# Start-up of the first two token tiles rearranged across the Scalar, Vector, GpSimd, Tensor and Sync engines, with the activation-ready counts renumbered

A Trainium2 kernel in raw Bass, reviewed for correctness before it was run.

## The reference

~~~python
import numpy as np
import jax
import jax.numpy as jnp
def _softmax(x, axis=-1):
    return jax.nn.softmax(x, axis=axis)
def _gelu(x):
    return jax.nn.gelu(x, approximate=True)
def _silu(x):
    return jax.nn.silu(x)
def _sigmoid(x):
    return jax.nn.sigmoid(x)
def _layernorm(x, axis=-1, eps=1e-05):
    m = jnp.mean(x, axis=axis, keepdims=True)
    v = jnp.var(x, axis=axis, keepdims=True)
    return (x - m) / jnp.sqrt(v + eps)
def _scatter_add(tgt, idx, src, axis=0):
    return tgt.at[idx].add(src)
def _segment_sum(src, seg, n):
    return jax.ops.segment_sum(src, seg, n)
kernel_name = 'mk_cond_seq_d1_seqx_r4_389f8b'
def setup_inputs(seed: int=0):
    np.random.seed(seed)
    _w = jnp.asarray
    def _rec_inputs():
        import jax
        import jax.numpy as jnp
        _rk = jax.random.key(seed)
        x = -0.0003929 + 0.9999 * jax.random.normal(jax.random.fold_in(_rk, 1), (32, 256, 256), jnp.float32)
        _lenS = 256 - jax.random.randint(jax.random.fold_in(_rk, 7), (32,), 0, max(1, 256 // 4) + 1, jnp.int32)
        _lenS2 = 256 - jax.random.randint(jax.random.fold_in(_rk, 8), (32,), 0, max(1, 256 // 4) + 1, jnp.int32)
        cond_256 = -0.0209273 + 1.04763 * jax.random.normal(jax.random.fold_in(_rk, 11), (32, 64), jnp.float32)
        return (x, cond_256)
    x, cond_256 = _rec_inputs()
    def _L0_cond_setup():
        import jax, jax.numpy as jnp
        import numpy as np
        EPS = 1e-06
        def act_quant(x):
            scale = 127.0 / jnp.clip(jnp.max(jnp.abs(x), axis=-1, keepdims=True), 1e-05, None)
            return jnp.clip(jnp.round(x * scale), -128.0, 127.0) / scale
        def weight_quant(w):
            scale = 1.0 / jnp.clip(jnp.mean(jnp.abs(w)), 1e-05, None)
            return jnp.clip(jnp.round(w * scale), -1.0, 1.0) / scale
        key = jax.random.key(seed)
        k0, k1, k2, k3, k4 = jax.random.split(key, 5)
        B, S, D, FF, C = (4, 1024, 256, 1024, 64)
        return {'x': jax.random.normal(k0, (B, S, D), jnp.float32), 'cond': jax.random.normal(k1, (B, C), jnp.float32), 'norm_w': jax.random.normal(k2, (D, C), jnp.float32) * 0.02, 'up_w': jax.random.normal(k3, (2 * FF, D), jnp.float32) * 0.02, 'down_w': jax.random.normal(k4, (D, FF), jnp.float32) * 0.02}
    _L0_cond_all = _L0_cond_setup()
    _L0_cond_in = {k: v for k, v in _L0_cond_all.items() if k in ('norm_w', 'up_w', 'down_w')}
    del _L0_cond_all
    return {'x': x, 'cond_256': cond_256, 'L0_cond_norm_w': _L0_cond_in['norm_w'], 'L0_cond_up_w': _L0_cond_in['up_w'], 'L0_cond_down_w': _L0_cond_in['down_w']}
def reference(x, cond_256, L0_cond_norm_w, L0_cond_up_w, L0_cond_down_w):
    import jax
    import jax.numpy as jnp
    def _L0_cond_ref(x, cond, norm_w, up_w, down_w):
        import jax, jax.numpy as jnp
        import numpy as np
        EPS = 1e-06
        def act_quant(x):
            scale = 127.0 / jnp.clip(jnp.max(jnp.abs(x), axis=-1, keepdims=True), 1e-05, None)
            return jnp.clip(jnp.round(x * scale), -128.0, 127.0) / scale
        def weight_quant(w):
            scale = 1.0 / jnp.clip(jnp.mean(jnp.abs(w)), 1e-05, None)
            return jnp.clip(jnp.round(w * scale), -1.0, 1.0) / scale
        scale = cond @ norm_w.T + 1.0
        ms = jnp.mean(x * x, axis=-1, keepdims=True)
        h = x * (scale[:, None, :] * jax.lax.rsqrt(ms + EPS))
        u = h @ up_w.T
        val, gate = jnp.split(u, 2, axis=-1)
        h = val * jax.nn.gelu(gate, approximate=False)
        hq = h + jax.lax.stop_gradient(act_quant(h) - h)
        wq = down_w + jax.lax.stop_gradient(weight_quant(down_w) - down_w)
        y = hq @ wq.T
        return y + x
    x = _L0_cond_ref(x, cond_256, L0_cond_norm_w, L0_cond_up_w, L0_cond_down_w)
    return x
_drawn_inputs = setup_inputs
def setup_inputs(seed=0):
    import zlib
    import numpy as np
    out = dict(_drawn_inputs(seed))
    spreads = {}
    factors = {'cond_256': 8.0, 'L0_cond_norm_w': 8.0}
    for name, (base, spread) in spreads.items():
        noise = np.random.default_rng([zlib.crc32(name.encode()), seed]).standard_normal(out[name].shape)
        drawn = base * np.exp(spread * noise) if base else spread * noise
        out[name] = jnp.asarray(drawn.astype(out[name].dtype))
    for name, factor in factors.items():
        out[name] = (out[name] * factor).astype(out[name].dtype)
    return out
~~~

## The kernel before

This version passed the check below.

~~~python
from contextlib import ExitStack
import concourse.bass as bass
from concourse import mybir
P = 128
def build(nc, x, x_t, cond_norm, up_w_t, down_w_t, out):
    fp32, fp32r, bf16, i16 = mybir.dt.float32, mybir.dt.float32r, mybir.dt.bfloat16, mybir.dt.int16
    ALU, ACT, AX = mybir.AluOpType, mybir.ActivationFunctionType, mybir.AxisListType
    B, _, _, D = x.shape
    D = x.shape[3]
    TPB = x.shape[2]
    C = cond_norm.shape[0]
    KD = D // P
    NP = up_w_t.shape[0]
    W = up_w_t.shape[4]
    FF = NP * W
    KF = FF // P
    TILES = B * TPB
    UNIT = 4
    UNITS = TILES // UNIT
    RMS_EPS = 1e-6
    CLIP = 1e-5
    ROUND = 1.5 * 2.0 ** 23
    ctx = ExitStack()
    with ctx:
        def sb(name, shape, dt):
            return ctx.enter_context(nc.sbuf_tensor(name, shape, dt))
        def ps(name, shape, dt):
            return ctx.enter_context(nc.psum_tensor(name, shape, dt))
        def sem(name):
            return ctx.enter_context(nc.semaphore(name))
        up_raw = sb("up_raw", [P, NP * 2, KD, W], fp32)
        up_hi = sb("up_hi", [P, NP * 2, KD, W], fp32r)
        up_lo = sb("up_lo", [P, NP * 2, KD, W], fp32r)
        down_raw = sb("down_raw", [P, KF, D], fp32)
        down_tmp = sb("down_tmp", [P, KF, D], fp32)
        down_t = sb("down_t", [P, KF, D], bf16)
        cond_norm_sb = sb("cond_norm_sb", [C, B + D], fp32)
        warm = sb("warm", [P, 256], bf16)
        scale_t = sb("scale_t", [P, KD, B], fp32)
        ones = sb("ones", [P, P], fp32)
        ident = sb("ident", [P, P], bf16)
        minus_half = sb("minus_half", [P, 1], fp32)
        rms_eps = sb("rms_eps", [P, 1], fp32)
        abs_sum = sb("abs_sum", [P, 1], fp32)
        mean_abs = sb("mean_abs", [P, 1], fp32)
        down_scale = sb("down_scale", [P, 1], fp32)
        x_all = sb("x_all", [P, B, TPB, D], fp32)
        xt_in = [sb(f"xt_in{i}", [P, KD, TPB, P], fp32) for i in range(2)]
        scaled = [sb(f"scaled{i}", [P, KD, P], fp32) for i in range(2)]
        a_hi = [sb(f"a_hi{i}", [P, KD, P], fp32r) for i in range(UNIT)]
        a_lo = [sb(f"a_lo{i}", [P, KD, P], fp32r) for i in range(UNIT)]
        squares = [sb(f"squares{i}", [P, D], fp32) for i in range(2)]
        mean_sq = sb("mean_sq", [P, UNIT], fp32)
        mean_sq_eps = sb("mean_sq_eps", [P, UNIT], fp32)
        rstd = sb("rstd", [P, UNIT], fp32)
        gelu = [sb(f"gelu{i}", [P, W], fp32) for i in range(NP)]
        h = [sb(f"h{i}", [P, FF], fp32) for i in range(2)]
        h_max = sb("h_max", [P, UNIT], fp32)
        last_max = sb("last_max", [P, 3], fp32)
        q_step = sb("q_step", [P, UNIT], fp32)
        q_scale = sb("q_scale", [P, UNIT], fp32)
        y_scale = sb("y_scale", [P, 2 * UNIT], fp32)
        q_rounded = [sb(f"q_rounded{i}", [P, FF], fp32) for i in range(2)]
        q = [sb(f"q{i}", [P, FF], bf16) for i in range(2)]
        q_t = [sb(f"q_t{i}", [P, KF, P], bf16) for i in range(2 * UNIT)]
        y_sb = [sb(f"y_sb{i}", [P, TPB, D], fp32) for i in range(4)]
        p_gate = [ps(f"p_gate{i}", [P, W], fp32) for i in range(NP)]
        p_val = [ps(f"p_val{i}", [P, W], fp32) for i in range(NP)]
        p_y = [ps(f"p_y{i}", [P, 512], fp32) for i in range(4)]
        scale_bank = [p_y[0], p_y[3]]
        TAIL = TILES - UNIT - 3
        p_tail = [p_y[1], p_y[2], p_y[3], p_y[0], p_gate[0], p_val[0]]
        p_last = [p_gate[1][:, :].bitcast(bf16), p_val[1][:, :].bitcast(bf16)]
        HALF = FF // 2
        LAST_AT = TILES - 2
        COLS = D // 2
        last_bank = [p_y[1], p_y[2]]
        def y_bank(u, j):
            static = isinstance(u, int) and UNIT * u + j >= TAIL
            return p_tail[UNIT * u + j - TAIL] if static else p_y[j % 2]
        up_in = [sem(f"up_in{i}") for i in range(NP * 2 * KD)]
        down_in = sem("down_in")
        cond_norm_in = sem("cond_norm_in")
        warm_ready = sem("warm_ready")
        xt_landed = [sem(f"xt_landed{i}") for i in range(2)]
        x_landed = [sem(f"x_landed{i}") for i in range(2)]
        stored = [sem(f"stored{i}") for i in range(4)]
        consts_ready = sem("consts_ready")
        ident_ready = sem("ident_ready")
        pool_step = sem("pool_step")
        dve_step = sem("dve_step")
        last_step = sem("last_step")
        last_rounded = sem("last_rounded")
        last_q = [sem(f"last_q{i}") for i in range(2)]
        last_qt = [sem(f"last_qt{i}") for i in range(2)]
        last_qt_ready = [sem(f"last_qt_ready{i}") for i in range(2)]
        scale_done = sem("scale_done")
        scale_ready = sem("scale_ready")
        up_hi_ready = sem("up_hi_ready")
        up_lo_ready = sem("up_lo_ready")
        abs_ready = sem("abs_ready")
        total_done = sem("total_done")
        ternary_step = sem("ternary_step")
        down_ready = sem("down_ready")
        y_scale_ready = sem("y_scale_ready")
        first_a_ready = sem("first_a_ready")
        a_ready = sem("a_ready")
        a_hi_ready = sem("a_hi_ready")
        squares_done = sem("squares_done")
        rstd_ready = sem("rstd_ready")
        gate_done = sem("gate_done")
        val_done = sem("val_done")
        gelu_done = sem("gelu_done")
        h_done = sem("h_done")
        q_rounded_ready = sem("q_rounded_ready")
        q_ready = sem("q_ready")
        qt_landed = [sem(f"qt_landed{i}") for i in range(2 * UNIT)]
        y_done = sem("y_done")
        y_ready = sem("y_ready")
        def slot(u, j):
            return (j + UNIT, 1) if isinstance(u, int) and u == UNITS - 1 else (j, u + 1)
        def downs_at(j, first, last):
            if first or j % TPB:
                return 0
            return TPB if not last else int(j == 0)
        def early(t, c):
            return t + TPB * c
        def y_slot(u, i):
            return i + 2 if isinstance(u, int) and u == UNITS - 1 else i
        def units(eng, body, last=None):
            body(0, True)
            with eng.Fori(1, UNITS) as u:
                body(u, False)
        block = ctx.enter_context(nc.Block())
        @block.sync
        def _(sp):
            def load_xt(u, i):
                sp.dma_start(xt_in[i][:, :, :, :].rearrange("p k j q -> p (k j q)"),
                             x_t[bass.ds(2 * u + i, 1)].rearrange("b p k j q -> p (b k j q)")).then_inc(xt_landed[i], 16)
            def load_x(u, i):
                b = 2 * u + i
                sp.dma_start(x_all[:, bass.ds(b, 1), :, :],
                             x[bass.ds(b, 1)].rearrange("b p j d -> p b j d")).then_inc(x_landed[i], 16)
            def store(u, i):
                b = 2 * u + i
                n = y_slot(u, i)
                sp.wait_ge(y_ready, UNIT * u + TPB * i + TPB)
                sp.dma_start(out[bass.ds(b, 1)].rearrange("b p j d -> p b j d"),
                             y_sb[n][:, :, :].rearrange("p (b j) d -> p b j d", b=1)).then_inc(stored[n], 16)
            tiles = sp.alloc_register("tiles")
            def transpose(u, j):
                count = UNIT * u + j + 1
                if not isinstance(u, int):
                    sp.reg_mov(tiles, count)
                    count = tiles
                sp.wait_ge(q_ready, 1)
                sp.wait_ge(q_ready, count)
                n, _ = slot(u, j)
                sp.dma_start_transpose(q_t[n][:, :, :], q[j % 2][:, :]).then_inc(qt_landed[n], 16)
            def load_up(c, k):
                sp.dma_start(up_raw[:, c, k, :], up_w_t[c // 2, c % 2, :, k, :]).then_inc(up_in[c * KD + k], 16)
            load_up(0, 0)
            load_xt(0, 0)
            load_up(0, 1)
            load_up(1, 0)
            load_up(1, 1)
            load_x(0, 0)
            for c in (2, 3):
                for k in range(KD):
                    load_up(c, k)
            load_xt(0, 1)
            sp.dma_start(down_raw[:, :, :], down_w_t).then_inc(down_in, 16)
            load_x(0, 1)
            def unit(u, first, last):
                for j in range(UNIT):
                    i = j // TPB
                    if j >= 1:
                        transpose(u, j - 1)
                    elif not first:
                        transpose(u - 1, UNIT - 1)
                    if j % TPB == 0 and not first and not last:
                        store(u - 1, i)
                    if j % TPB == TPB - 1 and not last:
                        if first and j == 1:
                            sp.wait_ge(first_a_ready, 1)
                        sp.wait_ge(a_ready, UNIT * u + j)
                        sp.wait_ge(squares_done, UNIT * u + j)
                        load_xt(u + 1, i)
                        load_x(u + 1, i)
            unit(0, True, False)
            with sp.Fori(1, UNITS - 1) as u:
                unit(u, False, False)
            unit(UNITS - 1, False, True)
            store(UNITS - 2, 0)
            store(UNITS - 2, 1)
            store(UNITS - 1, 0)
            sp.wait_ge(y_ready, TILES - 1)
            sp.dma_start(out[B - 1, :, 0, :], y_sb[3][:, 0, :]).then_inc(stored[3], 16)
            sp.wait_ge(y_ready, TILES + 1)
            sp.dma_start(out[B - 1, :, 1, COLS:D], y_sb[3][:, 1, COLS:D]).then_inc(stored[3], 16)
            for i in range(2):
                sp.wait_ge(stored[i], 16 * UNITS)
            sp.wait_ge(stored[2], 16)
            sp.wait_ge(stored[3], 16 * 3)
        @block.gpsimd
        def _(pool):
            pool.dma_start(cond_norm_sb[:, :], cond_norm).then_inc(cond_norm_in, 16)
            pool.memset(ones[:, :], 1.0).then_inc(consts_ready, 1)
            pool.memset(minus_half[:, :], -0.5).then_inc(pool_step, 1)
            pool.memset(rms_eps[:, :], RMS_EPS).then_inc(pool_step, 1)
            pool.memset(ident[:, :], 0.0).then_inc(pool_step, 1)
            pool.wait_ge(pool_step, 3)
            pool.affine_select(out=ident[:, :], in_=ident[:, :], compare_op=ALU.not_equal, fill=1.0, base=0,
                               pattern=[[-1, P]], channel_multiplier=1).then_inc(ident_ready, 1)
            pool.wait_ge(scale_ready, KD)
            BEFORE, PER_TILE = 3 + 2 + 2, 3
            def mean(t, j):
                pool.wait_ge(squares_done, t + 1)
                pool.tensor_tensor(mean_sq_eps[:, j:j + 1], mean_sq[:, j:j + 1], rms_eps[:, :],
                                   ALU.add).then_inc(pool_step, 1)
            def root(j, step):
                pool.wait_ge(pool_step, step)
                pool.tensor_tensor(rstd[:, j:j + 1], mean_sq_eps[:, j:j + 1], minus_half[:, :],
                                   ALU.pow).then_inc(rstd_ready, 1)
            def product(u, j):
                i, half = j // TPB, j % TPB
                scale = scale_t[:, :, bass.ds(2 * u + i, 1)].to_broadcast([P, KD, P])
                pool.tensor_tensor(scaled[j % 2][:, :, :], xt_in[i][:, :, half, :], scale,
                                   ALU.mult).then_inc(pool_step, 1)
                pool.tensor_tensor(a_hi[j][:, :, :], xt_in[i][:, :, half, :], scale,
                                   ALU.mult).then_inc(pool_step, 1)
            def low_part(j, step):
                pool.wait_ge(pool_step, step)
                pool.tensor_tensor(a_lo[j][:, :, :], scaled[j % 2][:, :, :], a_hi[j][:, :, :].bitcast(fp32),
                                   ALU.subtract).then_inc(a_ready, 1)
            pool.wait_ge(xt_landed[0], 16)
            product(0, 1)
            low_part(1, 5)
            mean(0, 0)
            root(0, 6)
            mean(1, 1)
            root(1, 7)
            for j in range(TPB, UNIT):
                if j % TPB == 0:
                    pool.wait_ge(xt_landed[j // TPB], 16)
                product(0, j)
                low_part(j, BEFORE + PER_TILE * (j - 2) + 2)
                mean(j, j)
                root(j, BEFORE + PER_TILE * (j - 2) + 3)
            with pool.Fori(1, UNITS) as u:
                for j in range(UNIT):
                    t = UNIT * u + j
                    step = BEFORE + PER_TILE * (t - 2)
                    if j % TPB == 0:
                        pool.wait_ge(xt_landed[j // TPB], 16 * (u + 1))
                    pool.wait_ge(val_done, NP * (t - 2))
                    mean(t, j)
                    product(u, j)
                    low_part(j, step + 3)
                    root(j, step + 3)
        @block.scalar
        def _(act):
            def square(u, j, first=False):
                if not (first and j < 2):
                    act.wait_ge(squares_done, UNIT * u + j - 1)
                i = j // TPB
                if j % TPB == 0:
                    act.wait_ge(x_landed[i], 16 * (u + 1))
                b = 2 * u + i
                act.activation(squares[j % 2][:, :], x_all[:, bass.ds(b, 1), j % TPB, :].rearrange("p b d -> p (b d)"), ACT.Square,
                               scale=D ** -0.5, accum_out=mean_sq[:, j:j + 1]).then_inc(squares_done, 1)
            def integers(u, j, first):
                t = UNIT * u + j
                act.wait_ge(q_rounded_ready, t + 1)
                if not (first and j < 2):
                    before = (u, j - 2) if j >= 2 else (u - 1, j - 2 + UNIT)
                    n, count = slot(*before)
                    act.wait_ge(qt_landed[n], 16 * count)
                act.activation(q[j % 2][:, :], q_rounded[j % 2][:, :], ACT.Copy, bias=-ROUND).then_inc(q_ready, 1)
            def high_part(c, k):
                act.wait_ge(up_in[c * KD + k], 16)
                act.activation(up_hi[:, c, k, :], up_raw[:, c, k, :], ACT.Copy).then_inc(up_hi_ready, 1)
            def early_gelu(t, c):
                n = early(t, c)
                act.wait_ge(rstd_ready, t + 1)
                act.wait_ge(gate_done, n + 1)
                if c:
                    act.wait_ge(h_done, n - 1)
                act.activation(gelu[t][:, :], p_gate[t][:, :], ACT.Gelu,
                               scale=rstd[:, t:t + 1]).then_inc(gelu_done, 1)
            act.preload_act_table(ACT.Gelu)
            for c in range(2):
                for k in range(KD):
                    high_part(c, k)
            square(0, 0, True)
            square(0, 1, True)
            high_part(2, 0)
            early_gelu(0, 0)
            high_part(2, 1)
            high_part(3, 0)
            high_part(3, 1)
            early_gelu(1, 0)
            early_gelu(0, 1)
            act.wait_ge(down_in, 16)
            act.activation(down_tmp[:, :, :], down_raw[:, :, :], ACT.Abs, accum_out=abs_sum[:, :]).then_inc(abs_ready, 1)
            square(0, 2)
            early_gelu(1, 1)
            integers(0, 0, True)
            square(0, 3)
            def unit(u, first, last=False):
                for j in range(TPB if first else 0, UNIT):
                    t = UNIT * u + j
                    act.wait_ge(rstd_ready, t + 1)
                    for c in range(NP):
                        act.wait_ge(gate_done, NP * t + c + 1)
                        act.wait_ge(h_done, NP * (t - 1) + c + 1)
                        act.activation(gelu[c][:, :], p_gate[c][:, :], ACT.Gelu,
                                       scale=rstd[:, j:j + 1]).then_inc(gelu_done, 1)
                        if c == 0 and j >= 1:
                            integers(u, j - 1, first)
                        elif c == 0:
                            integers(u - 1, UNIT - 1, False)
                    if first and j == TPB:
                        act.wait_ge(ternary_step, 4)
                        act.activation(down_t[:, :, :], down_tmp[:, :, :], ACT.Copy, bias=-ROUND).then_inc(down_ready, 1)
                    if j + 2 < UNIT:
                        square(u, j + 2)
                    elif not last:
                        square(u + 1, j + 2 - UNIT)
            unit(0, True)
            with act.Fori(1, UNITS - 1) as u:
                unit(u, False)
            unit(UNITS - 1, False, last=True)
            act.wait_ge(last_rounded, 1)
            n, count = slot(UNITS - 1, UNIT - 3)
            act.wait_ge(qt_landed[n], 16 * count)
            act.activation(q[1][:, 0:HALF], q_rounded[1][:, 0:HALF], ACT.Copy, bias=-ROUND).then_inc(last_q[0], 1)
            act.wait_ge(last_qt[0], 1)
            act.activation(q_t[-1][:, 0:KF // 2, :], p_last[0][:, 0:HALF].rearrange("p (k t) -> p k t", t=P),
                           ACT.Copy).then_inc(last_qt_ready[0], 1)
            act.wait_ge(y_ready, TILES)
            act.dma_start(out[B - 1, :, 1, 0:COLS], y_sb[3][:, 1, 0:COLS]).then_inc(stored[3], 16)
        @block.vector
        def _(dve):
            nc.vector.memset(warm[:, :], 1.0).then_inc(warm_ready, 1)
            for i in range(2):
                dve.sem_inc(stored[i], 16)
            for k in range(KD):
                dve.wait_ge(scale_done, k + 1)
                nc.vector.tensor_scalar(scale_t[:, k, :], scale_bank[k][:, 0:B], 1.0, None,
                                        ALU.add).then_inc(scale_ready, 1)
            dve.wait_ge(xt_landed[0], 16)
            for k in range(KD):
                dve.wait_ge(scale_ready, k + 1)
                nc.vector.tensor_scalar(a_hi[0][:, k, :], xt_in[0][:, k, 0, :], scale_t[:, k, 0:1], None,
                                        ALU.mult).then_inc(a_hi_ready, 1)
            dve.wait_ge(a_hi_ready, KD)
            for k in range(KD):
                last_low = nc.vector.scalar_tensor_tensor(a_lo[0][:, k, :], xt_in[0][:, k, 0, :], scale_t[:, k, 0:1],
                                                          a_hi[0][:, k, :].bitcast(fp32),
                                                          op0=ALU.mult, op1=ALU.subtract)
            last_low.then_inc(first_a_ready, 1)
            def low_part(c, k):
                dve.wait_ge(up_hi_ready, c * KD + k + 1)
                nc.vector.tensor_tensor(up_lo[:, c, k, :], up_raw[:, c, k, :], up_hi[:, c, k, :].bitcast(fp32),
                                        ALU.subtract).then_inc(up_lo_ready, 1)
            def early_h(t, c):
                n = early(t, c)
                dve.wait_ge(rstd_ready, t + 1)
                dve.wait_ge(val_done, n + 1)
                dve.wait_ge(gelu_done, n + 1)
                nc.vector.scalar_tensor_tensor(h[t][:, c * W:(c + 1) * W], p_val[t][:, :], rstd[:, t:t + 1],
                                               gelu[t][:, :], op0=ALU.mult, op1=ALU.mult).then_inc(h_done, 1)
            def ternary(stage):
                if stage == 0:
                    dve.wait_ge(total_done, 1)
                    nc.vector.tensor_scalar(mean_abs[:, :], p_y[1][:, 0:1], 1.0 / (FF * D), CLIP,
                                            ALU.mult, ALU.max).then_inc(ternary_step, 1)
                    dve.wait_ge(ternary_step, 1)
                    nc.vector.reciprocal(down_scale[:, :], mean_abs[:, :]).then_inc(ternary_step, 1)
                    dve.wait_ge(ternary_step, 2)
                    nc.vector.tensor_scalar(down_tmp[:, :, :], down_raw[:, :, :], down_scale[:, 0:1], ROUND,
                                            ALU.mult, ALU.add).then_inc(ternary_step, 1)
                if stage == 1:
                    dve.wait_ge(ternary_step, 3)
                    nc.vector.tensor_scalar(down_tmp[:, :, :], down_tmp[:, :, :], ROUND + 1.0, ROUND - 1.0,
                                            ALU.min, ALU.max).then_inc(ternary_step, 1)
            PER_TILE = 3
            def finish(u, j):
                i, half = j // TPB, j % TPB
                t = UNIT * u + j
                dve.wait_ge(y_done, t + 1)
                dve.wait_ge(y_scale_ready, t + 1)
                n, m = y_slot(u, i), slot(u, j)[0]
                if half == 0 and n == i:
                    dve.wait_ge(stored[i], 16 * (u + 1))
                nc.vector.scalar_tensor_tensor(y_sb[n][:, half, :], y_bank(u, j)[:, 0:D], y_scale[:, m:m + 1],
                                               x_all[:, bass.ds(2 * u + i, 1), half, :].rearrange("p b d -> p (b d)"),
                                               op0=ALU.mult, op1=ALU.add).then_inc(y_ready, 1)
            def last_quantised(t, s):
                j = t % UNIT
                dve.wait_ge(h_done, NP * (t + 1))
                nc.vector.tensor_reduce(last_max[:, 2:3], h[s][:, HALF:FF], axis=AX.X, op=ALU.max,
                                        apply_absolute_value=True).then_inc(last_step, 1)
                dve.wait_ge(last_step, 3)
                nc.vector.tensor_scalar(q_step[:, j:j + 1], last_max[:, 2:3], last_max[:, 1:2], 1.0 / 127.0,
                                        ALU.max, ALU.mult).then_inc(last_step, 1)
                dve.wait_ge(last_step, 4)
                nc.vector.reciprocal(q_scale[:, j:j + 1], q_step[:, j:j + 1]).then_inc(last_step, 1)
                finish(TAIL // UNIT, TAIL % UNIT)
                dve.wait_ge(q_ready, t - 1)
                dve.wait_ge(last_step, 5)
                for half, done in ((0, last_rounded), (1, last_step)):
                    cols = slice(half * HALF, (half + 1) * HALF)
                    nc.vector.tensor_scalar(q_rounded[s][:, cols], h[s][:, cols], q_scale[:, j:j + 1], ROUND,
                                            ALU.mult, ALU.add).then_inc(done, 1)
                m = slot(t // UNIT, j)[0]
                nc.vector.tensor_scalar(y_scale[:, m:m + 1], q_step[:, j:j + 1], mean_abs[:, 0:1], None,
                                        ALU.mult).then_inc(y_scale_ready, 1)
                n, count = slot(t // UNIT, j - 2)
                dve.wait_ge(qt_landed[n], 16 * count)
                dve.wait_ge(last_step, 6)
                nc.vector.tensor_scalar(q[s][:, HALF:FF], q_rounded[s][:, HALF:FF], ROUND, None,
                                        ALU.subtract).then_inc(last_q[1], 1)
            def quantised(u, j, t):
                s = j % 2
                step = PER_TILE * t
                is_early = isinstance(u, int) and u == 0 and j < TPB
                if is_early:
                    dve.wait_ge(h_done, early(j, NP - 1) + 1)
                else:
                    dve.wait_ge(h_done, NP * (t + 1))
                nc.vector.tensor_reduce(h_max[:, j:j + 1], h[s][:, :], axis=AX.X, op=ALU.max,
                                        apply_absolute_value=True).then_inc(dve_step, 1)
                dve.wait_ge(dve_step, step + 1)
                nc.vector.tensor_scalar(q_step[:, j:j + 1], h_max[:, j:j + 1], CLIP, 1.0 / 127.0,
                                        ALU.max, ALU.mult).then_inc(dve_step, 1)
                dve.wait_ge(dve_step, step + 2)
                nc.vector.reciprocal(q_scale[:, j:j + 1], q_step[:, j:j + 1]).then_inc(dve_step, 1)
                if not is_early:
                    dve.wait_ge(q_ready, t - 1)
                dve.wait_ge(dve_step, step + 3)
                nc.vector.tensor_scalar(q_rounded[s][:, :], h[s][:, :], q_scale[:, j:j + 1], ROUND,
                                        ALU.mult, ALU.add).then_inc(q_rounded_ready, 1)
            def rescale(u, j):
                m = slot(u, j)[0]
                nc.vector.tensor_scalar(y_scale[:, m:m + 1], q_step[:, j:j + 1], mean_abs[:, 0:1], None,
                                        ALU.mult).then_inc(y_scale_ready, 1)
            for c in range(2):
                for k in range(KD):
                    low_part(c, k)
            low_part(2, 0)
            early_h(0, 0)
            low_part(2, 1)
            low_part(3, 0)
            low_part(3, 1)
            early_h(1, 0)
            early_h(0, 1)
            quantised(0, 0, 0)
            early_h(1, 1)
            quantised(0, 1, 1)
            def unit(u, first, last=False):
                for j in range(TPB if first else 0, UNIT):
                    t, s = UNIT * u + j, j % 2
                    dve.wait_ge(rstd_ready, t + 1)
                    for c in range(NP):
                        dve.wait_ge(val_done, NP * t + c + 1)
                        dve.wait_ge(gelu_done, NP * t + c + 1)
                        nc.vector.scalar_tensor_tensor(h[s][:, c * W:(c + 1) * W], p_val[c][:, :],
                                                       rstd[:, j:j + 1], gelu[c][:, :],
                                                       op0=ALU.mult, op1=ALU.mult).then_inc(h_done, 1)
                        if first and j == TPB:
                            ternary(c)
                        if first and j == TPB and c == 0:
                            for done in range(TPB):
                                rescale(0, done)
                        if last and j == UNIT - 1 and c == 0:
                            dve.wait_ge(h_done, NP * t + 1)
                            nc.vector.tensor_reduce(last_max[:, 0:1], h[s][:, 0:HALF], axis=AX.X, op=ALU.max,
                                                    apply_absolute_value=True).then_inc(last_step, 1)
                            dve.wait_ge(last_step, 1)
                            nc.vector.tensor_scalar(last_max[:, 1:2], last_max[:, 0:1], CLIP, None,
                                                    ALU.max).then_inc(last_step, 1)
                        if downs_at(j, first, last) > c:
                            finish(u - 1, j + c)
                    if last and j == UNIT - 1:
                        last_quantised(t, s)
                        break
                    quantised(u, j, t)
                    rescale(u, j)
            unit(0, True)
            with dve.Fori(1, UNITS - 1) as u:
                unit(u, False)
            unit(UNITS - 1, False, last=True)
            for t in range(TAIL + 1, TILES - 1):
                finish(t // UNIT, t % UNIT)
                if t == TAIL + 2:
                    dve.wait_ge(last_qt[1], 1)
                    nc.vector.tensor_copy(q_t[-1][:, KF // 2:KF, :],
                                          p_last[1][:, 0:HALF].rearrange("p (k t) -> p k t", t=P)
                                          ).then_inc(last_qt_ready[1], 1)
            dve.wait_ge(y_scale_ready, TILES)
            for half in range(2):
                dve.wait_ge(y_done, TILES + half)
                cols = slice(half * COLS, (half + 1) * COLS)
                nc.vector.scalar_tensor_tensor(y_sb[3][:, 1, cols], last_bank[half][:, 0:COLS], y_scale[:, 7:8],
                                               x_all[:, B - 1, 1, cols], op0=ALU.mult,
                                               op1=ALU.add).then_inc(y_ready, 1)
        @block.tensor
        def _(pe):
            def keep_busy(times):
                for _ in range(times):
                    nc.tensor.matmul(p_y[2][:, 0:256], warm[:, 0:P], warm[:, :], start=True, stop=True)
            pe.wait_ge(warm_ready, 1)
            keep_busy(10)
            pe.wait_ge(cond_norm_in, 16)
            for k in range(KD):
                nc.tensor.matmul(scale_bank[k][:, 0:B], cond_norm_sb[:, B + k * P:B + (k + 1) * P],
                                 cond_norm_sb[:, 0:B], start=True, stop=True).then_inc(scale_done, 1)
            keep_busy(4)
            def early_up(t, c):
                n = early(t, c)
                if t == 1 and c == 0:
                    pe.wait_ge(a_ready, 1)
                for which, bank, done, read in ((0, p_gate[t], gate_done, gelu_done), (1, p_val[t], val_done, h_done)):
                    col = 2 * c + which
                    if c:
                        pe.wait_ge(read, n - 1)
                    for k in range(KD):
                        if t == 0 and c == 0 and which == 0:
                            pe.wait_ge(a_hi_ready, k + 1)
                        if t == 0:
                            pe.wait_ge(up_hi_ready, col * KD + k + 1)
                        nc.tensor.matmul(bank[:, :], a_hi[t][:, k, :], up_hi[:, col, k, :], start=(k == 0), stop=False)
                        if t == 0 and n == 0 and which == 0 and k == 0:
                            pe.wait_ge(first_a_ready, 1)
                        nc.tensor.matmul(bank[:, :], a_lo[t][:, k, :], up_hi[:, col, k, :], start=False, stop=False)
                    for k in range(KD):
                        if t == 0:
                            pe.wait_ge(up_lo_ready, col * KD + k + 1)
                        last = nc.tensor.matmul(bank[:, :], a_hi[t][:, k, :], up_lo[:, col, k, :],
                                                start=False, stop=(k == KD - 1))
                    last.then_inc(done, 1)
            def up(u, j, c):
                t = UNIT * u + j
                if c == 0:
                    pe.wait_ge(a_ready, t)
                for which, bank, done, read in ((0, p_gate[c], gate_done, gelu_done), (1, p_val[c], val_done, h_done)):
                    col = 2 * c + which
                    pe.wait_ge(read, NP * (t - 1) + c + 1)
                    products = [(a_lo[j], up_hi), (a_hi[j], up_lo), (a_hi[j], up_hi)]
                    for n, (a, w) in enumerate(products):
                        for k in range(KD):
                            last = nc.tensor.matmul(bank[:, :], a[:, k, :], w[:, col, k, :],
                                                    start=(n == 0 and k == 0),
                                                    stop=(n == len(products) - 1 and k == KD - 1))
                    last.then_inc(done, 1)
            def down(u, j):
                t = UNIT * u + j
                n, count = slot(u, j)
                pe.wait_ge(qt_landed[n], 16 * count)
                bank = y_bank(u, j)
                if bank in p_gate:
                    pe.wait_ge(gelu_done, NP * (TILES - 1) + p_gate.index(bank) + 1)
                elif bank in p_val:
                    pe.wait_ge(h_done, NP * (TILES - 1) + p_val.index(bank) + 1)
                elif isinstance(u, int) and t >= TAIL and bank is p_y[0]:
                    pe.wait_ge(y_ready, TAIL)
                for k in range(KF):
                    last = nc.tensor.matmul(bank[:, 0:D], q_t[n][:, k, :], down_t[:, k, :],
                                            start=(k == 0), stop=(k == KF - 1))
                last.then_inc(y_done, 1)
            def last_down():
                for half in range(2):
                    pe.wait_ge(y_ready, TAIL + 1 + half)
                    for k in range(KF):
                        if half == 0 and k % (KF // 2) == 0:
                            pe.wait_ge(last_qt_ready[k // (KF // 2)], 1)
                        last = nc.tensor.matmul(last_bank[half][:, 0:COLS], q_t[-1][:, k, :],
                                                down_t[:, k, half * COLS:(half + 1) * COLS],
                                                start=(k == 0), stop=(k == KF - 1))
                    last.then_inc(y_done, 1)
            def unit(u, first, last=False):
                for j in range(TPB if first else 0, UNIT):
                    up(u, j, 0)
                    for n in range(downs_at(j, first, last)):
                        down(u - 1, j + n)
                    if first and j == TPB:
                        pe.wait_ge(consts_ready, 1)
                        pe.wait_ge(abs_ready, 1)
                        nc.tensor.matmul(p_y[1][:, 0:1], ones[:, :], abs_sum[:, :], start=True,
                                         stop=True).then_inc(total_done, 1)
                    up(u, j, 1)
            for c in range(NP):
                for t in range(TPB):
                    early_up(t, c)
            unit(0, True)
            pe.wait_ge(down_ready, 1)
            with pe.Fori(1, UNITS - 1) as u:
                unit(u, False)
            unit(UNITS - 1, False, last=True)
            for t in range(TAIL, TILES):
                if t == LAST_AT:
                    pe.wait_ge(ident_ready, 1)
                    for half in range(2):
                        pe.wait_ge(last_q[half], 1)
                        for k in range(KF // 2):
                            col = half * HALF + k * P
                            last = nc.tensor.transpose(p_last[half][:, k * P:(k + 1) * P], q[1][:, col:col + P],
                                                       ident[:, :])
                        last.then_inc(last_qt[half], 1)
                if t < TILES - 1:
                    down(t // UNIT, t % UNIT)
            last_down()
def kernel(x, cond_256, L0_cond_norm_w, L0_cond_up_w, L0_cond_down_w):
    import numpy as np
    import concourse.bacc as bacc
    from concourse.bass_utils import run_bass_kernel_spmd
    B, S, D = x.shape
    KD, TPB = D // P, S // P
    FF = L0_cond_down_w.shape[1]
    W = 512
    tokens = np.ascontiguousarray(x).reshape(B, P, TPB, D)
    laid = {
        "x": tokens,
        "x_t": np.ascontiguousarray(tokens.reshape(B, P, TPB, KD, P).transpose(0, 4, 3, 2, 1)),
        "cond_norm": np.ascontiguousarray(np.concatenate([np.asarray(cond_256).T, np.asarray(L0_cond_norm_w).T], axis=1)),
        "up_w_t": np.ascontiguousarray(
            np.asarray(L0_cond_up_w).reshape(2, FF // W, W, KD, P)[::-1].transpose(1, 0, 4, 3, 2)),
        "down_w_t": np.ascontiguousarray(np.asarray(L0_cond_down_w).reshape(D, FF // P, P).transpose(2, 1, 0)),
    }
    nc = bacc.Bacc("TRN2", target_bir_lowering=False, num_devices=1)
    args = [nc.dram_tensor(name, a.shape, mybir.dt.from_np(a.dtype), kind="ExternalInput").ap()
            for name, a in laid.items()]
    out = nc.dram_tensor("out", (B, P, TPB, D), mybir.dt.float32, kind="ExternalOutput").ap()
    build(nc, *args, out)
    r = run_bass_kernel_spmd(nc, [laid], core_ids=[0])
    return r.results[0]["out"].reshape(B, S, D)
~~~

## The change

The change shortens the time until the tensor engine does useful work. Tile 1's activation split leaves GpSimd: ScalarE writes its high part and VectorE its low part. The first gate and value blocks of tiles 0 and 1 are interleaved per weight piece, so each piece serves both tiles as soon as it is rounded. The conditioning load moves to the Activation DMA queue, and the second pair's first input block is prefetched before the transposes begin.

~~~diff
--- before.py
+++ after.py
@@ -105,8 +105,9 @@
         y_scale_ready = sem("y_scale_ready")
         first_a_ready = sem("first_a_ready")
         a_ready = sem("a_ready")
         a_hi_ready = sem("a_hi_ready")
+        second_a_hi_ready = sem("second_a_hi_ready")
         squares_done = sem("squares_done")
         rstd_ready = sem("rstd_ready")
         gate_done = sem("gate_done")
         val_done = sem("val_done")
@@ -170,8 +171,12 @@
                     load_up(c, k)
             load_xt(0, 1)
             sp.dma_start(down_raw[:, :, :], down_w_t).then_inc(down_in, 16)
             load_x(0, 1)
+            sp.wait_ge(first_a_ready, TPB)
+            load_xt(1, 0)
+            sp.wait_ge(squares_done, TPB)
+            load_x(1, 0)
             def unit(u, first, last):
                 for j in range(UNIT):
                     i = j // TPB
                     if j >= 1:
@@ -179,12 +184,10 @@
                     elif not first:
                         transpose(u - 1, UNIT - 1)
                     if j % TPB == 0 and not first and not last:
                         store(u - 1, i)
-                    if j % TPB == TPB - 1 and not last:
-                        if first and j == 1:
-                            sp.wait_ge(first_a_ready, 1)
-                        sp.wait_ge(a_ready, UNIT * u + j)
+                    if j % TPB == TPB - 1 and not last and not (first and j == 1):
+                        sp.wait_ge(a_ready, UNIT * u + j - 1)
                         sp.wait_ge(squares_done, UNIT * u + j)
                         load_xt(u + 1, i)
                         load_x(u + 1, i)
             unit(0, True, False)
@@ -203,18 +206,17 @@
             sp.wait_ge(stored[2], 16)
             sp.wait_ge(stored[3], 16 * 3)
         @block.gpsimd
         def _(pool):
-            pool.dma_start(cond_norm_sb[:, :], cond_norm).then_inc(cond_norm_in, 16)
             pool.memset(ones[:, :], 1.0).then_inc(consts_ready, 1)
             pool.memset(minus_half[:, :], -0.5).then_inc(pool_step, 1)
             pool.memset(rms_eps[:, :], RMS_EPS).then_inc(pool_step, 1)
             pool.memset(ident[:, :], 0.0).then_inc(pool_step, 1)
             pool.wait_ge(pool_step, 3)
             pool.affine_select(out=ident[:, :], in_=ident[:, :], compare_op=ALU.not_equal, fill=1.0, base=0,
                                pattern=[[-1, P]], channel_multiplier=1).then_inc(ident_ready, 1)
             pool.wait_ge(scale_ready, KD)
-            BEFORE, PER_TILE = 3 + 2 + 2, 3
+            BEFORE, PER_TILE = 3 + 2, 3
             def mean(t, j):
                 pool.wait_ge(squares_done, t + 1)
                 pool.tensor_tensor(mean_sq_eps[:, j:j + 1], mean_sq[:, j:j + 1], rms_eps[:, :],
                                    ALU.add).then_inc(pool_step, 1)
@@ -232,15 +234,12 @@
             def low_part(j, step):
                 pool.wait_ge(pool_step, step)
                 pool.tensor_tensor(a_lo[j][:, :, :], scaled[j % 2][:, :, :], a_hi[j][:, :, :].bitcast(fp32),
                                    ALU.subtract).then_inc(a_ready, 1)
-            pool.wait_ge(xt_landed[0], 16)
-            product(0, 1)
-            low_part(1, 5)
             mean(0, 0)
-            root(0, 6)
+            root(0, 4)
             mean(1, 1)
-            root(1, 7)
+            root(1, 5)
             for j in range(TPB, UNIT):
                 if j % TPB == 0:
                     pool.wait_ge(xt_landed[j // TPB], 16)
                 product(0, j)
@@ -287,12 +286,19 @@
                 if c:
                     act.wait_ge(h_done, n - 1)
                 act.activation(gelu[t][:, :], p_gate[t][:, :], ACT.Gelu,
                                scale=rstd[:, t:t + 1]).then_inc(gelu_done, 1)
+            act.dma_start(cond_norm_sb[:, :], cond_norm).then_inc(cond_norm_in, 16)
             act.preload_act_table(ACT.Gelu)
-            for c in range(2):
-                for k in range(KD):
-                    high_part(c, k)
+            high_part(0, 0)
+            act.wait_ge(xt_landed[0], 16)
+            for k in range(KD):
+                act.wait_ge(scale_ready, k + 1)
+                act.activation(a_hi[1][:, k, :], xt_in[0][:, k, 1, :], ACT.Copy,
+                               scale=scale_t[:, k, 0:1]).then_inc(second_a_hi_ready, 1)
+            high_part(0, 1)
+            for k in range(KD):
+                high_part(1, k)
             square(0, 0, True)
             square(0, 1, True)
             high_part(2, 0)
             early_gelu(0, 0)
@@ -353,14 +359,14 @@
             for k in range(KD):
                 dve.wait_ge(scale_ready, k + 1)
                 nc.vector.tensor_scalar(a_hi[0][:, k, :], xt_in[0][:, k, 0, :], scale_t[:, k, 0:1], None,
                                         ALU.mult).then_inc(a_hi_ready, 1)
-            dve.wait_ge(a_hi_ready, KD)
-            for k in range(KD):
-                last_low = nc.vector.scalar_tensor_tensor(a_lo[0][:, k, :], xt_in[0][:, k, 0, :], scale_t[:, k, 0:1],
-                                                          a_hi[0][:, k, :].bitcast(fp32),
+            def x_low_part(t):
+                for k in range(KD):
+                    last = nc.vector.scalar_tensor_tensor(a_lo[t][:, k, :], xt_in[0][:, k, t, :], scale_t[:, k, 0:1],
+                                                          a_hi[t][:, k, :].bitcast(fp32),
                                                           op0=ALU.mult, op1=ALU.subtract)
-            last_low.then_inc(first_a_ready, 1)
+                last.then_inc(first_a_ready, 1)
             def low_part(c, k):
                 dve.wait_ge(up_hi_ready, c * KD + k + 1)
                 nc.vector.tensor_tensor(up_lo[:, c, k, :], up_raw[:, c, k, :], up_hi[:, c, k, :].bitcast(fp32),
                                         ALU.subtract).then_inc(up_lo_ready, 1)
@@ -445,11 +451,16 @@
             def rescale(u, j):
                 m = slot(u, j)[0]
                 nc.vector.tensor_scalar(y_scale[:, m:m + 1], q_step[:, j:j + 1], mean_abs[:, 0:1], None,
                                         ALU.mult).then_inc(y_scale_ready, 1)
-            for c in range(2):
-                for k in range(KD):
-                    low_part(c, k)
+            dve.wait_ge(a_hi_ready, KD)
+            x_low_part(0)
+            low_part(0, 0)
+            dve.wait_ge(second_a_hi_ready, KD)
+            x_low_part(1)
+            low_part(0, 1)
+            for k in range(KD):
+                low_part(1, k)
             low_part(2, 0)
             early_h(0, 0)
             low_part(2, 1)
             low_part(3, 0)
@@ -511,30 +522,45 @@
             def keep_busy(times):
                 for _ in range(times):
                     nc.tensor.matmul(p_y[2][:, 0:256], warm[:, 0:P], warm[:, :], start=True, stop=True)
             pe.wait_ge(warm_ready, 1)
-            keep_busy(10)
+            keep_busy(13)
             pe.wait_ge(cond_norm_in, 16)
             for k in range(KD):
                 nc.tensor.matmul(scale_bank[k][:, 0:B], cond_norm_sb[:, B + k * P:B + (k + 1) * P],
                                  cond_norm_sb[:, 0:B], start=True, stop=True).then_inc(scale_done, 1)
-            keep_busy(4)
-            def early_up(t, c):
-                n = early(t, c)
-                if t == 1 and c == 0:
-                    pe.wait_ge(a_ready, 1)
+            keep_busy(2)
+            def first_blocks():
+                for which, banks, done in ((0, p_gate, gate_done), (1, p_val, val_done)):
+                    for k in range(KD):
+                        piece = which * KD + k + 1
+                        hi, lo = up_hi[:, which, k, :], up_lo[:, which, k, :]
+                        pe.wait_ge(up_hi_ready, piece)
+                        pe.wait_ge(a_hi_ready, k + 1)
+                        nc.tensor.matmul(banks[0][:, :], a_hi[0][:, k, :], hi, start=(k == 0), stop=False)
+                        pe.wait_ge(second_a_hi_ready, k + 1)
+                        nc.tensor.matmul(banks[1][:, :], a_hi[1][:, k, :], hi, start=(k == 0), stop=False)
+                        pe.wait_ge(first_a_ready, 1)
+                        nc.tensor.matmul(banks[0][:, :], a_lo[0][:, k, :], hi, start=False, stop=False)
+                        if piece > 1:
+                            nc.tensor.matmul(banks[1][:, :], a_lo[1][:, k, :], hi, start=False, stop=False)
+                        pe.wait_ge(up_lo_ready, piece)
+                        last = [nc.tensor.matmul(banks[t][:, :], a_hi[t][:, k, :], lo, start=False, stop=(k == KD - 1))
+                                for t in range(TPB)]
+                        if piece == 1:
+                            pe.wait_ge(first_a_ready, TPB)
+                            nc.tensor.matmul(banks[1][:, :], a_lo[1][:, k, :], hi, start=False, stop=False)
+                    for t in range(TPB):
+                        last[t].then_inc(done, 1)
+            def second_block(t):
+                n = early(t, 1)
                 for which, bank, done, read in ((0, p_gate[t], gate_done, gelu_done), (1, p_val[t], val_done, h_done)):
-                    col = 2 * c + which
-                    if c:
-                        pe.wait_ge(read, n - 1)
+                    col = 2 + which
+                    pe.wait_ge(read, n - 1)
                     for k in range(KD):
-                        if t == 0 and c == 0 and which == 0:
-                            pe.wait_ge(a_hi_ready, k + 1)
                         if t == 0:
                             pe.wait_ge(up_hi_ready, col * KD + k + 1)
                         nc.tensor.matmul(bank[:, :], a_hi[t][:, k, :], up_hi[:, col, k, :], start=(k == 0), stop=False)
-                        if t == 0 and n == 0 and which == 0 and k == 0:
-                            pe.wait_ge(first_a_ready, 1)
                         nc.tensor.matmul(bank[:, :], a_lo[t][:, k, :], up_hi[:, col, k, :], start=False, stop=False)
                     for k in range(KD):
                         if t == 0:
                             pe.wait_ge(up_lo_ready, col * KD + k + 1)
@@ -543,9 +569,9 @@
                     last.then_inc(done, 1)
             def up(u, j, c):
                 t = UNIT * u + j
                 if c == 0:
-                    pe.wait_ge(a_ready, t)
+                    pe.wait_ge(a_ready, t - 1)
                 for which, bank, done, read in ((0, p_gate[c], gate_done, gelu_done), (1, p_val[c], val_done, h_done)):
                     col = 2 * c + which
                     pe.wait_ge(read, NP * (t - 1) + c + 1)
                     products = [(a_lo[j], up_hi), (a_hi[j], up_lo), (a_hi[j], up_hi)]
@@ -590,11 +616,11 @@
                         pe.wait_ge(abs_ready, 1)
                         nc.tensor.matmul(p_y[1][:, 0:1], ones[:, :], abs_sum[:, :], start=True,
                                          stop=True).then_inc(total_done, 1)
                     up(u, j, 1)
-            for c in range(NP):
-                for t in range(TPB):
-                    early_up(t, c)
+            first_blocks()
+            for t in range(TPB):
+                second_block(t)
             unit(0, True)
             pe.wait_ge(down_ready, 1)
             with pe.Fori(1, UNITS - 1) as u:
                 unit(u, False)
~~~

## The check

The check is the build for the chip, then a run in the instruction-level simulator with its race detector on. The run must end, and the outputs must be finite and agree with the reference within bounds. The ways it can end:

A. it passes
B. a data race: two accesses to the same memory (SBUF, PSUM or DRAM) that nothing orders, a PSUM bank conflict among them
C. a semaphore race: a wait that different increments can meet, or an increment or clear that is not ordered with a wait and can change what the wait sees
D. deadlock or hang: instructions wait on each other for ever, whether the build finds the cycle, the simulator stops, or the run times out
E. NaN or inf turns up in an output or on the way
F. wrong values: finite, but they differ from the reference by more than the check allows
G. a read of memory that was never written or still holds another tile's data, or an access out of bounds
H. the build refuses the kernel: no space, an operand or instruction that the hardware rules do not allow, or a check of the builder such as low-precision accumulation
I. the chip stops the program with an error

## The review, before the run

Sizes used: KD=2, TPB=2, NP=2, UNIT=4, UNITS=16, TILES=64.

**`a_ready` renumbering (highest risk).** GpSimd no longer handles tile 1, so the count after tile t (t≥2) is t−1.
- PE waits `a_ready, t - 1`. Its first use is t=2, value 1, which is tile 2's increment.
- SP waits `UNIT * u + j - 1`. At u=0, j=3 that is 2 (tile 3). At u=1, j=1 it is 4 (tile 5), so both halves of `xt_in[0]` have been read before the reload.
- No old-numbered wait remains. Tiles 0 and 1 use `first_a_ready` and `second_a_hi_ready`.

**`pool_step`.** Three memsets give 3. `mean(0,0)` makes 4 and `root(0, 4)` matches; `mean(1,1)` makes 5 and `root(1, 5)` matches.
- With BEFORE=5, j=2: the products reach 7, `low_part` waits 7, the mean reaches 8, and the root waits 8. For j=3 the waits are 10 and 11.
- Loop t=4: step=11, the mean makes 12, the products make 14, and both waits are step+3=14. Each tile adds three.

**`xt_in[0]` reuse.** The early `load_xt(1, 0)` follows `sp.wait_ge(first_a_ready, TPB)`. The second increment comes from `x_low_part(1)`.
- That call runs after both DVE reads for tile 0 and after `dve.wait_ge(second_a_hi_ready, KD)`. ScalarE's two reads are therefore ordered transitively.
- GpSimd no longer reads this buffer in unit 0.
- `xt_landed[0]` cannot mix two loads: the waits for 16 on ACT and DVE both precede the second load's issue. GpSimd's first wait on it is for 32.
- `load_x(1, 0)` follows `squares_done >= 2`, so `x_landed[0]` had reached 16. It also writes a different batch of `x_all`.
- The old j=1 load is excluded by `not (first and j == 1)`, so nothing is loaded twice.

**`a_hi[1]`, `a_lo[1]`.** PE waits `second_a_hi_ready, k + 1` before each high part.
- For piece 1 the low product is held until `first_a_ready, TPB`. Later pieces follow that wait in PE order.
- GpSimd's rewrite at t=5 waits `val_done >= 6`. That covers PE's reads and, through them, the ACT and DVE accesses.

**PSUM in `first_blocks`.** Two accumulation groups are open at once, but in separate full banks (`p_gate[0]`/`p_gate[1]`, then `p_val`). The Trainium skill page "PSUM — Partial Sum Buffer" says a starting matmul clears bits only in its own bank, so neither group disturbs the other.
- Each bank receives all six products. Start is on the first product at k=0; stop is on the last at k=1.
- The deferred piece-1 product falls before k=1, so `last[t]` is the final write to its bank.
- `gate_done` and `val_done` still count (t0,c0), (t1,c0), (t0,c1), (t1,c1). `second_block` keeps `read >= n - 1`.

**Order of `up_hi_ready` and `up_lo_ready`.** ACT still emits (0,0), (0,1), (1,0), (1,1), and DVE follows the same order. `piece = which * KD + k + 1` matches.

**Deadlock.** ACT issues the `cond_norm` DMA before any wait. PE then forms the scale, DVE releases `scale_ready`, ACT writes `a_hi[1]`, and DVE finishes `x_low_part(1)`.
- DVE's `low_part(0, 0)` needs only `high_part(0, 0)`, which ACT runs before its scale wait.
- SP's two new waits need no transpose. No cycle was found.

**Numerics and operands.** ACT `Copy` with a [P,1] scale writes fp32r, the rounding path already used for `up_hi`. `x_low_part` subtracts the stored high part, so a different rounding would be compensated.
- Tile 1 is batch 0, so `scale_t[:, k, 0:1]` is the right column. Shapes are [128,128] on both sides.
- `cond_norm` needs no cast, so a hardware-generated DMA is allowed by the skill page "DMA: Bandwidth & Descriptors".

**Least trusted place.** The early `load_xt(1, 0)` on SP, because ScalarE's reads are protected only through DVE's chain. That chain is complete. A smaller doubt is whether the builder accepts `Copy` with a pointer scale; the ScalarE skill page allows per-partition pointer operands for scale.

Chances: A 88%, B 3%, C 2%, D 2%, E 0.5%, F 1.5%, G 0.5%, H 2%, I 0.5%.

Forecast: A

## The result

The version passed the check.

## An earlier try

An earlier version of this change failed with a semaphore race:

~~~text
SemaphoreRace: SP (I-67) increments semaphore 113:x_landed0 from 16 to 32 and is not ordered after Activation (I-349)'s wait for it >= 16, which can be met by SP (I-57) (incremented it to 16) and also by this update: on hardware the wait may pass after either.
~~~

From that version to this one:

~~~diff
--- before.py
+++ after.py
@@ -174,6 +174,7 @@
             load_x(0, 1)
             sp.wait_ge(first_a_ready, TPB)
             load_xt(1, 0)
+            sp.wait_ge(squares_done, TPB)
             load_x(1, 0)
             def unit(u, first, last):
                 for j in range(UNIT):
~~~

## Which parts matter

Each of these was run through the same check:

- the change without its part at lines 183 to 207 (from `if j % TPB == TPB - 1 and not last:`) of the kernel before: failed with a data race ("RaceCondition: Single-core race (core 0) / WRITE(cond_norm_sb) without proper synchronization with prior op WRITE(cond_norm_sb) that updates cond_norm_in to 16, but this WRITE only waited on cond_norm_in >= 0. Both are SDMA packets (numbered per (queue, engine) ring, over the whole run, in the order their producers registered them): prior is packets on HWDGE queue of Activation (qActDynamicHW) engines 0,1,2,3,4,5,6,7,8,9,10,11,12,13,14,15 (#0 on engine 0); current is packets on SWDGE queue 0 (qPoolDynamic) engines 0,1,2,3,4,5,6,7,8,9,10,11,12,13,14,15 (#")
- the change without its part at lines 216 to 294 (from `BEFORE, PER_TILE = 3 + 2 + 2, 3`) of the kernel before: deadlocked ("DeadlockException: Deadlock detected! / simulate(): machine quiescent with 19 timeline(s) still parked — deadlock: /   core 0 I-1045: parked on DeviceAcquire { device: Engine { engine: PE, component: WAIT_STAGE }, role: OTHER, parts: DeviceParts { mask: 65535, mode: 0 } }")

## Why

**The early `load_x(1, 0)`: decided by the earlier try.** Without `sp.wait_ge(squares_done, TPB)` the check reported a semaphore race on `x_landed0`. SP's second increment, 16 to 32, was not ordered after Activation's wait for 16.

The wait above it, `sp.wait_ge(first_a_ready, TPB)`, does not help. ScalarE writes `a_hi[1]` first, then runs three more `high_part` calls, and only then `square(0, 0, True)`, which contains `act.wait_ge(x_landed[i], 16 * (u + 1))`. `first_a_ready` can reach 2 while ScalarE is still before that wait.

`squares_done` is incremented by the squares themselves, so a count of 2 proves the wait has passed. The data were never the issue: the load fills batch 2 of `x_all`, while the squares read batch 0. By this argument a count of 1 would also order the wait; that was not run.

**The early `load_xt(1, 0)`.** Here `first_a_ready >= 2` is the right guard.
- The second increment comes from `x_low_part(1)`, after `dve.wait_ge(second_a_hi_ready, KD)`.
- Both ScalarE reads of `xt_in[0]`, and its wait for `xt_landed[0]`, come before that. VectorE's own reads and wait precede it in program order.
- GpSimd's first wait on `xt_landed[0]` is now for 32.
- A wait for 1 could leave `x_low_part(1)` reading a buffer that is being refilled. Not run.

**The `cond_norm` move: its two halves belong together.**
- Restoring before-lines 183 to 207 brings back the Pool DMA beside the Activation one. The check reported two unordered writes of `cond_norm_sb`.
- Leaving out the changes at 216 to 294 removes the Activation DMA while the Pool one is already gone, and the run deadlocked. In PE's code order `pe.wait_ge(cond_norm_in, 16)` stands after the warm-up and before the scale matmuls. No engine's code then increments that semaphore, so there is no holder at all. By the code PE must stop there. The message names a parked PE instruction but not its semaphore.

**Renumbered counts.** GpSimd no longer handles tile 1, so `a_ready` is t−1 after tile t.
- PE waits `t - 1`. SP waits `UNIT * u + j - 1`: 2 at u=0, j=3 (tile 3), and 4 at u=1, j=1 (tile 5).
- Keeping the old `t` on PE would wait for the following tile's low part, and at the last tile for a count of 63, while `a_ready` ends at 62. Not run alone.
- `pool_step` goes 3, 4, 5 through the two means. Tile 2 ends at 8, tile 3 at 11, which equals `step` for t=4. There the mean and two products give 14, the value both waits name.

**`first_blocks`.** Tiles 0 and 1 accumulate in different banks, so each `start=(k == 0)` clears only its own group, as the Trainium skill page "PSUM — Partial Sum Buffer" describes.
- The delayed low product of piece 1 runs at k=0, before the stopping matmul at k=1.
- The increments on `last[t]` therefore mark the final write of each bank, and six products reach each bank.

**Numerics.** ScalarE now rounds `a_hi[1]`, and `x_low_part` subtracts the stored value. A small difference in rounding goes into the low part. The pass shows the total error is within bounds.

**Not settled.** Both left-out runs removed several edits at once, and each stopped at its first fault. The deadlocked run also had no increment of `second_a_hi_ready`, for which VectorE and PE wait, so by the code it would have hung even with the DMA in place. Neither tests the renumbering, the removed j=1 load or `BEFORE` separately. Those rest on the counts above and on the pass.

## On a chip

The pass gives no measured gain in start-up time, and whether ScalarE's `Copy` with a per-partition scale rounds to fp32r on the chip as simulated rests on nothing shown. The order kept on `x_landed[0]` matters there too: the skill page "DMA: Bandwidth & Descriptors" says that early engine completions of a second DMA can fill the count of a first one on the same semaphore, and here the code lets the second start only after the first wait has passed.

## The review in hindsight

The forecast of A was right. The steps that decided it were the counts for `a_ready` and `pool_step`, and the chain through `second_a_hi_ready` to `first_a_ready`; all hold in the code.

One step was true but incomplete. The review wrote "`load_x(1, 0)` follows `squares_done >= 2`, so `x_landed[0]` had reached 16." What it leaves out is ScalarE's wait for 16: `square(0, 0, True)` contains that wait and increments `squares_done` afterwards, so a count of 2 shows that 16 was reached and that the wait has already passed.

The review also named `load_xt(1, 0)` as the least trusted place. The earlier try failed on its neighbour `load_x(1, 0)`, which the chain through `first_a_ready` does not cover. Reading ScalarE's order, with `a_hi[1]` well before the first square, would have shown that `load_x(1, 0)` depends on the added `squares_done` wait.

## What to carry to other kernels

When a load is issued earlier, check its completion semaphore as well as its buffer: for a `wait_ge`, the new increment must come after every wait for the previous count has passed, or the engine that issues the load must already know that the previous count has been reached, even when the data go elsewhere. A guard that covers one load need not cover the next one, so find each waiter in its own engine's order. When a DMA moves to another queue, check that exactly one copy remains: the runs here show a data race with two and a deadlock when both were missing.
